# A change to a kernel

A Trainium2 kernel in raw Bass. Each change is traced through the code before it is run; then its result is given, and at the end why.

## The inputs

From the reference program:

~~~python
kernel_name = 'mk_decoder_preln_d4_seqx_r4_181b19'
~~~

The reference program's inputs, by name, type and shape:

~~~text
x: float32 [2, 512, 256]
ctx_1024: float32 [2, 1024, 256]
fside_BxSxS2_0: float32 [2, 512, 1024]
mask_BxS2_if1: int32 [2, 1024]
mask_BxSxS2_ik1: int32 [2, 512, 1024]
L0_attn_ln1_w: float32 [256]
L0_attn_ln1_b: float32 [256]
L0_attn_conv_w: float32 [256, 1, 4]
L0_attn_conv_b: float32 [256]
L0_attn_qk_w: float32 [256, 256]
L0_attn_v_w: float32 [256, 256]
L0_attn_g_w: float32 [256, 256]
L0_attn_g_b: float32 [256]
L0_attn_o_w: float32 [256, 256]
L0_attn_onorm_w: float32 [256]
L0_attn_onorm_b: float32 [256]
L0_attn_gamma_attn: float32 [16, 1, 1]
L0_attn_ln2_w: float32 [256]
L0_attn_ln2_b: float32 [256]
L0_attn_gate_w: float32 [1024, 256]
L0_attn_up_w: float32 [1024, 256]
L0_attn_down_w: float32 [256, 1024]
L0_attn_gamma1: float32 [256]
L0_attn_gamma2: float32 [256]
L0_ffn_A: float32 [6, 100, 16]
L0_ffn_B: float32 [6, 16, 256]
L0_ffn_w_gate: float32 [256, 6]
L0_ffn_wt_w: float32 [256, 256]
L0_ffn_wt_b: float32 [256]
L0_ffn_wd_w: float32 [256, 256]
L0_ffn_wd_b: float32 [256]
L0_ffn_scale: float32 [1]
L1_attn_time_mix_k: float32 [256]
L1_attn_time_mix_v: float32 [256]
L1_attn_time_mix_r: float32 [256]
L1_attn_W_k: float32 [256, 256]
L1_attn_W_v: float32 [256, 256]
L1_attn_W_r: float32 [256, 256]
L1_attn_W_o: float32 [256, 256]
L1_attn_time_decay: float32 [256]
L1_attn_time_first: float32 [256]
L1_xattn_W0: float32 [256, 256]
L1_xattn_W1: float32 [256, 256]
L1_ffn_w1: float32 [1024, 256]
L1_ffn_b1: float32 [1024]
L1_ffn_w2: float32 [256, 1024]
L1_ffn_b2: float32 [256]
L2_attn_w_qkv: float32 [3072, 256]
L2_attn_w_proj: float32 [256, 1024]
L2_attn_b_proj: float32 [256]
L2_xattn_wq_k: float32 [256, 256]
L2_xattn_wq_b: float32 [256]
L2_xattn_wk_k: float32 [256, 256]
L2_xattn_wk_b: float32 [256]
L2_xattn_wv_k: float32 [256, 256]
L2_xattn_wv_b: float32 [256]
L2_xattn_wo_k: float32 [256, 256]
L2_xattn_wo_b: float32 [256]
L2_ffn_Win: float32 [256, 64]
L2_ffn_bin_: float32 [64]
L2_ffn_W1: float32 [64, 16]
L2_ffn_b1: float32 [64, 16]
L2_ffn_W2: float32 [64, 16]
L2_ffn_b2: float32 [64]
L2_ffn_Wout: float32 [64, 256]
L2_ffn_bout: float32 [256]
L3_attn_W_attn: float32 [256, 768]
L3_attn_b_attn: float32 [768]
L3_attn_W_proj: float32 [256, 256]
L3_attn_b_proj: float32 [256]
L3_attn_temperature: float32 [1]
L3_xattn_Wq: float32 [1024, 256]
L3_xattn_bq: float32 [1024]
L3_xattn_Wk: float32 [1024, 256]
L3_xattn_bk: float32 [1024]
L3_xattn_Wv: float32 [1024, 256]
L3_xattn_bv: float32 [1024]
L3_xattn_Wo: float32 [256, 1024]
L3_xattn_bo: float32 [256]
L3_ffn_W1: float32 [1024, 256]
L3_ffn_b1: float32 [1024]
L3_ffn_W2: float32 [256, 1024]
L3_ffn_b2: float32 [256]
~~~

## The kernel

This version passes the check below. Parts that the changes do not touch are left out, as marked.

~~~python
from contextlib import ExitStack
import concourse.bass as bass
import concourse.mybir as mybir
import numpy as np
from concourse.alu_op_type import AluOpType as OP
ACT = mybir.ActivationFunctionType
AX = mybir.AxisListType
F32 = mybir.dt.float32
# ... lines 9 to 14 stand in the diff
K = 1024
DC = D // P
FF = 1024
FC = FF // P
# ... lines 19 to 22 left out
FMIN = float(np.finfo(np.float32).min)
FEPS = float(np.finfo(np.float32).eps)
ROUND = 12582912.0
FX = 4096.0
# ... lines 27 to 32 stand in the diff
          "L1_attn_time_mix_k", "L1_attn_time_mix_v", "L1_attn_time_mix_r", "L1_attn_time_decay",
          "L1_attn_time_first", "L1_ffn_b2", "L2_attn_b_proj", "L2_xattn_wo_b", "L2_ffn_bout",
          "L3_attn_b_proj", "L3_xattn_bo", "L3_ffn_b2"]
VEC1024 = ["L1_ffn_b1", "L2_ffn_b1", "L3_ffn_b1"]
# ... lines 37 to 61 left out
    def up(self):
        self.line.n += self.line.step
        return self.line.sem, self.line.step
def view(t, off, *dims):
    n = int(np.prod(dims))
    ap = t[:, off:off + n]
    if len(dims) == 1:
        return ap
    names = "abcd"[:len(dims)]
    pat = "p (" + " ".join(names) + ") -> p " + " ".join(names)
    return ap.rearrange(pat, **{k: v for k, v in zip(names[1:], dims[1:])})
def half(n):
    return slice(n * S, (n + 1) * S)
class Kernel:
    LINES = dict(pe=24, dve=36, act=30, pool=16, dma=26)
    def __init__(self, nc, ctx, aps):
        self.nc, self.a = nc, aps
        self.pe, self.dve, self.act, self.pool, self.sp = nc.tensor, nc.vector, nc.scalar, nc.gpsimd, nc.sync
        self.lines = {e: [Line(ctx.enter_context(nc.semaphore(f"{e}_{i}")), 16 if e == "dma" else 1)
                          for i in range(n)] for e, n in self.LINES.items()}
        self.turn = dict.fromkeys(self.LINES, 0)
        self.stage_end = Signal(Line(ctx.enter_context(nc.semaphore("stage_end")), 1))
        self.stages = 0
        def sb(name, cols, dt=F32):
            return ctx.enter_context(nc.sbuf_tensor(name, [P, cols], dt))
        self.X = view(sb("resid", DC * NT), 0, DC, NT)
        self.Hn = view(sb("normed", DC * NT), 0, DC, NT)
        self.ctxK = view(sb("ctx_keys", 16 * D), 0, 16, D)
# ... lines 90 to 96 stand in the diff
        self.one = sb("mean_matrix", P)
        self.ones = sb("ones_matrix", P)
        self.iden = sb("identity", P)
        self.small = sb("small", 256)
        const = sb("constants", 3)
        self.eps, self.ln15, self.e9 = (const[:, j:j + 1] for j in range(3))
        self.ps = ctx.enter_context(nc.psum_tensor("ps", [P, 4096], F32))
    def signals(self, engine, n):
        lines = self.lines[engine]
        out = []
        for _ in range(n):
            out.append(Signal(lines[self.turn[engine] % len(lines)]))
            self.turn[engine] += 1
        return out
    def slot(self, i):
        return self.ps[:, i * 1024:(i + 1) * 1024]
    def bank(self, i):
        return self.ps[:, i * S:(i + 1) * S]
    def col(self, name, c=0):
        return self.vec[:, VCOL[name] + c:VCOL[name] + c + 1]
    def fence(self):
        self.stages += 1
        for e in (self.pe, self.dve, self.act, self.pool):
            e.drain().then_inc(*self.stage_end.up())
        for e in (self.pe, self.dve, self.act, self.pool, self.sp):
            e.wait_ge(*self.stage_end(4 * self.stages))
class Norm:
    def __init__(self, k, src, dst, sq, tmp, slots, w=None, b=None, put=None):
# ... lines 125 to 127 left out
        self.squared, self.logged, self.rstd = k.signals("act", 3)
# ... lines 129 to 144 left out
    def scalar(self, act):
        tmp = self.tmp
        for n in range(B):
            act.wait_ge(*self.centred(n + 1))
            act.activation(self.sq[:, :, half(n)], self.dst[:, :, half(n)], ACT.Square).then_inc(*self.squared.up())
# ... lines 150 to 156 stand in the diff
        k, dst = self.k, self.dst
        for w in free:
            dve.wait_ge(*w)
        for n in range(B):
            dve.wait_ge(*self.mean_done(n + 1))
            for c in range(DC):
                op = dve.tensor_tensor(dst[:, c, half(n)], self.src[:, c, half(n)], self.mean[:, half(n)], OP.subtract)
            op.then_inc(*self.centred.up())
        n_scaled = 0
        for n in range(B):
            dve.wait_ge(*self.rstd(n + 1))
            for c in range(DC):
                final = dst[:, c, half(n)] if self.put is None else self.put(c, n)
                if self.w is None:
                    op = dve.tensor_tensor(final, dst[:, c, half(n)], self.tmp[:, half(n)], OP.mult)
                    continue
                dve.tensor_tensor(dst[:, c, half(n)], dst[:, c, half(n)], self.tmp[:, half(n)],
                                  OP.mult).then_inc(*self.scaled.up())
                n_scaled += 1
                dve.wait_ge(*self.scaled(n_scaled))
                op = dve.tensor_scalar(final, dst[:, c, half(n)], k.col(self.w, c), k.col(self.b, c), OP.mult, OP.add)
            op.then_inc(*self.out.up())
def group(pe, ps, wT, src, kts, m, waits=()):
    for n in range(B):
        if waits:
            pe.wait_ge(*waits[n])
        for kt in range(kts):
            mm = pe.matmul(ps[:, half(n)], wT[:, kt, m * P:(m + 1) * P], src[:, kt, half(n)],
                           start=kt == 0, stop=kt == kts - 1)
    return mm
def l0_attn(k):
    a, A, Bt, w = k.a, k.WA, k.WB, k.work
    W = {n: view(A, i * 512, 2, 256) for i, n in enumerate(("qk", "v", "g", "o"))}
    Wg, Wu, Wd = view(A, 2048, 2, FF), view(A, 4096, 2, FF), view(A, 6144, FC, D)
    cosT, blk = view(Bt, 0, 2, S), view(Bt, 1024, P)
    tmp, sq, hin = view(w, 0, NT), view(w, K, 2, NT), view(w, 3 * K, 2, NT)
# ... lines 193 to 195 left out
    kk, v, gate = view(w, 7 * K, 2, NT), view(w, 9 * K, 2, NT), view(w, 11 * K, 2, NT)
# ... lines 197 to 200 left out
    norm = [tmp, view(w, 16 * K, NT)]
    kr, out, ao, x2 = xc, v, gate, hin
    h2, hid = view(w, 5 * K, 2, NT), view(w, 7 * K, FC, NT)
    sil = [view(w, 15 * K, NT), view(w, 16 * K, NT)]
    ln1 = Norm(k, k.X, hin, sq, tmp, (0, 1))
    ln2 = Norm(k, hin, k.Hn, sq, tmp, (2, 3), "L0_attn_ln1_w", "L0_attn_ln1_b", put=lambda c, n: hpad[:, c, n, 3:])
    ln3 = Norm(k, ao, k.Hn, sq, tmp, (2, 3), "L0_attn_onorm_w", "L0_attn_onorm_b")
# ... lines 208 to 211 left out
    tap, decay, floored, khat, state, memory, x2_done, hidden, mlp, resid = k.signals("dve", 10)
# ... lines 213 to 217 left out
    def tensor(pe):
# ... lines 219 to 223 left out
        for m in range(DC):
            group(pe, k.slot(m), W["qk"], xcf, DC, m).then_inc(*qk.up())
        group(pe, k.slot(2), W["v"], xcf, DC, 0).then_inc(*v_.up())
# ... lines 227 to 232 left out
        group(pe, k.slot(1), W["v"], xcf, DC, 1).then_inc(*v_.up())
        for m in range(DC):
            pe.wait_ge(*(v_out(1), floored(1))[m])
            group(pe, k.slot(2 + m), W["g"], xcf, DC, m).then_inc(*g_.up())
        pe.wait_ge(*memory(12))
        for m in range(DC):
            group(pe, k.slot(m), W["o"], out, DC, m).then_inc(*o_.up())
# ... lines 240 to 242 left out
        for m in range(FC):
            if m >= 2:
                pe.wait_ge(*silu(m - 1))
            group(pe, k.slot((2, 0)[m % 2]), Wg, h2, DC, m).then_inc(*gated.up())
            if m >= 2:
                pe.wait_ge(*hidden(m - 1))
            group(pe, k.slot((3, 1)[m % 2]), Wu, h2, DC, m).then_inc(*upped.up())
        pe.wait_ge(*hidden(FC))
# ... lines 251 to 256 stand in the diff
            act.wait_ge(*qk(m + 1))
            act.activation(kk[:, m, :], k.slot(m), ACT.Copy)
            act.activation(sq[:, m, :], k.slot(m), ACT.Square).then_inc(*qk_out.up())
        act.wait_ge(*v_(1))
        act.activation(v[:, 0, :], k.slot(2), ACT.Copy).then_inc(*v_out.up())
        for m in range(DC):
            act.wait_ge(*floored(m + 1))
            act.activation(norm[m], norm[m], ACT.Ln, scale=2.0 ** 30).then_inc(*n_log.up())
# ... lines 265 to 281 stand in the diff
                act.wait_ge(*hidden(m - 1))
            act.activation(sil[m % 2], k.slot((2, 0)[m % 2]), ACT.Silu).then_inc(*silu.up())
    def vector(dve):
        ln1.vector(dve)
# ... lines 286 to 288 left out
        for c in range(DC):
            dve.tensor_scalar(xc[:, c], hpad[:, c, :, 0:S], k.col("cw0", c), k.col("L0_attn_conv_b", c),
                              OP.mult, OP.add).then_inc(*tap.up())
            for j in range(1, 4):
                dve.wait_ge(*tap(4 * c + j))
                dve.scalar_tensor_tensor(out=xc[:, c], in0=hpad[:, c, :, j:j + S], scalar=k.col(f"cw{j}", c),
                                         in1=xc[:, c], op0=OP.mult, op1=OP.add).then_inc(*tap.up())
        dve.memset(ones, 1.0).then_inc(*decay.up())
        for c in range(DC):
            dve.wait_ge(*decay(1 + 3 * c))
            dve.tensor_scalar(gam, ones, k.col("gamma", c), None, OP.mult).then_inc(*decay.up())
# ... lines 300 to 338 left out
        for c in range(DC):
            dve.scalar_tensor_tensor(out=x2[:, c, :], in0=k.Hn[:, c, :], scalar=k.col("L0_attn_gamma1", c),
                                     in1=x2[:, c, :], op0=OP.mult, op1=OP.add).then_inc(*x2_done.up())
        ln4.vector(dve)
        for m in range(FC):
            dve.wait_ge(*silu(m + 1))
            dve.wait_ge(*upped(m + 1))
            dve.tensor_tensor(hid[:, m, :], k.slot((3, 1)[m % 2]), sil[m % 2], OP.mult).then_inc(*hidden.up())
        for m in range(DC):
            dve.wait_ge(*downed(m + 1))
            dve.scalar_tensor_tensor(out=x2[:, m, :], in0=k.slot(2 + m), scalar=k.col("L0_attn_gamma2", m),
                                     in1=x2[:, m, :], op0=OP.mult, op1=OP.add).then_inc(*mlp.up())
            dve.wait_ge(*mlp(m + 1))
            dve.tensor_tensor(k.X[:, m, :], k.X[:, m, :], x2[:, m, :], OP.add).then_inc(*resid.up())
# ... lines 353 to 369 left out
def l0_xattn(k):
    w = k.work
    sq, tmp = view(w, 0, 2, NT), view(w, 2 * K, NT)
    hid = [view(w, (3 + 4 * b) * K, 8, S) for b in range(B)]
    ln = Norm(k, k.X, k.Hn, sq, tmp, (0, 1))
    scored, mixed = k.signals("pe", 2)
    (gelu,) = k.signals("act", 1)
    (resid,) = k.signals("dve", 1)
    def tensor(pe):
        ln.tensor(pe)
        for b in range(B):
            pe.wait_ge(*ln.out(b + 1))
            for k2 in range(4):
                i = 4 * b + k2
                if i >= 4:
                    pe.wait_ge(*gelu(i - 3))
                ps = k.slot((i + 2) % 4)
                for j in range(2):
                    kt = 2 * k2 + j
                    for c in range(DC):
                        mm = pe.matmul(ps[:, half(j)], k.ctxT[:, c, b * S2 + kt * P:b * S2 + (kt + 1) * P],
                                       k.Hn[:, c, half(b)], start=c == 0, stop=c == 1)
                mm.then_inc(*scored.up())
        for b in range(B):
            pe.wait_ge(*gelu(4 * b + 4 if b else 6))
            ps = k.slot(2 + b)
            for m in range(DC):
                for kt in range(8):
                    mm = pe.matmul(ps[:, half(m)], k.ctxK[:, b * 8 + kt, m * P:(m + 1) * P], hid[b][:, kt, :],
# ... lines 399 to 405 stand in the diff
            act.activation(hid[b][:, 2 * k2:2 * k2 + 2, :],
                           k.slot((i + 2) % 4).rearrange("p (a s) -> p a s", a=2),
                           ACT.Gelu_apprx_tanh).then_inc(*gelu.up())
    def vector(dve):
        ln.vector(dve)
        for b in range(B):
            dve.wait_ge(*mixed(b + 1))
            dve.tensor_tensor(k.X[:, :, half(b)], k.slot(2 + b).rearrange("p (c s) -> p c s", c=2),
                              k.X[:, :, half(b)], OP.add).then_inc(*resid.up())
# ... lines 415 to 417 left out
def l0_ffn(k):
    a, w, Bt = k.a, k.work, k.WB
# ... lines 420 to 424 left out
    sq, tmp = view(w, 0, 2, NT), view(w, 2 * K, NT)
    PT = view(w, 3 * K, E_, NT)
# ... lines 427 to 429 left out
    zb, ex, gd = view(w, 12 * K, 2, NT), view(w, 14 * K, 2, NT), view(w, 16 * K, 2, NT)
    sbias = view(k.small, 192, 2)
    TILES = NT // P
    ln = Norm(k, k.X, k.Hn, sq, tmp, (0, 1))
    (loaded,) = k.signals("dma", 1)
    token, value, logit, turn, delta, down = k.signals("pe", 6)
    exped, turned, grown, logged = k.signals("act", 4)
    token_out, value_out, pick, weighed, z_done, bias_done, guard, resid = k.signals("dve", 8)
# ... lines 438 to 442 left out
    def tensor(pe):
# ... lines 444 to 462 left out
        for it in range(TILES + 1):
            if it < TILES:
# ... lines 465 to 469 left out
                for o, lo, hi in ((0, 0, 500), (S, 500, n + E_)):
                    for c in range(DC):
                        mm = pe.matmul(ps[:, o:o + hi - lo], k.Hn[:, c, it * P:(it + 1) * P], tokg[:, c, lo:hi],
# ... lines 473 to 490 left out
                                   start=e == 0, stop=e == E_ - 1)
            mm.then_inc(*delta.up())
        pe.wait_ge(*turned(TILES))
# ... lines 494 to 499 stand in the diff
                act.wait_ge(*pick(8 * it + 8))
                if it >= 2:
                    act.wait_ge(*turn(it - 1))
                ps, s = k.slot(2 + it % 2), sm[it % 2]
                for e in range(E_):
                    o = e * L_ if e < 5 else S
                    act.activation(prob[it % 2][:, e * L_:(e + 1) * L_], ps[:, o:o + L_], ACT.Exp, scale=1.0 / 16,
                                   bias=s[:, 8 + e:9 + e], accum_out=s[:, 16 + e:17 + e]).then_inc(*exped.up())
            if it:
                j = it - 1
                act.wait_ge(*turn(j + 1))
                act.activation(PT[0:L_, :, j * P:(j + 1) * P],
                               k.slot(j % 2)[0:L_, 0:E_ * P].rearrange("p (e t) -> p e t", e=E_),
                               ACT.Copy).then_inc(*turned.up())
        act.wait_ge(*bias_done(1))
        for m in range(DC):
            act.wait_ge(*down(m + 1))
            act.activation(ex[:, m, :], k.slot(m), ACT.Exp, scale=k.col("L0_ffn_scale"),
                           bias=sbias[:, m:m + 1]).then_inc(*grown.up())
            act.wait_ge(*guard(2 * m + 2))
            act.activation(ex[:, m, :], ex[:, m, :], ACT.Ln).then_inc(*logged.up())
    def vector(dve):
# ... lines 522 to 533 left out
        for it in range(TILES):
# ... lines 535 to 539 left out
            dve.tensor_reduce(mx[:, 0:5], ps[:, 0:500].rearrange("p (e l) -> p e l", e=5), AX.X,
                              OP.max).then_inc(*pick.up())
            dve.tensor_reduce(mx[:, 5:6], ps[:, S:S + L_], AX.X, OP.max).then_inc(*pick.up())
            dve.tensor_reduce(mx[:, 6:7], gl, AX.X, OP.max).then_inc(*pick.up())
# ... lines 544 to 549 left out
            dve.tensor_reduce(m2, eq, AX.X, OP.max).then_inc(*pick.up())
# ... lines 551 to 558 left out
        for h in range(B):
            dve.wait_ge(*delta(h + 1))
            dve.tensor_tensor(zb[:, :, half(h)], k.slot(2 + h).rearrange("p (c s) -> p c s", c=2), k.Hn[:, :, half(h)],
                              OP.add).then_inc(*z_done.up())
        dve.tensor_scalar(sbias, k.vec[:, VCOL["L0_ffn_wd_b"]:VCOL["L0_ffn_wd_b"] + 2], k.col("L0_ffn_scale"), None,
                          OP.mult).then_inc(*bias_done.up())
        for m in range(DC):
# ... lines 566 to 569 left out
            dve.tensor_tensor(k.X[:, m, :], k.X[:, m, :], k.Hn[:, m, :], OP.add).then_inc(*resid.up())
            dve.wait_ge(*logged(m + 1))
            dve.wait_ge(*resid(2 * m + 1))
            dve.tensor_tensor(k.X[:, m, :], k.X[:, m, :], ex[:, m, :], OP.add).then_inc(*resid.up())
# ... lines 574 to 577 left out
def l1_attn(k):
    a, w, A, Bt = k.a, k.work, k.WA, k.WB
    W = {n: view(Bt, i * 512, 2, 256) for i, n in enumerate(("k", "v", "r", "o"))}
    hp = view(Bt, 2048, 2, B, S + 1)
    sq, tmp = view(w, 0, 2, NT), view(w, 2 * K, NT)
# ... lines 583 to 585 left out
    kk, v, r = (view(w, o * K, 2, NT) for o in (7, 9, 11))
# ... lines 587 to 594 left out
    ln = Norm(k, k.X, k.Hn, sq, tmp, (0, 1), put=lambda c, n: hp[:, c, n, 1:])
    (loaded,) = k.signals("dma", 1)
    k_, v_, r_, o_ = k.signals("pe", 4)
    k_out, v_out, r_out, uk_out, prev_exp, new_exp, old_exp, cur_exp, logged, inverse = k.signals("act", 10)
    keep, mix, peak, setup, prev, top, old, total, wkv, resid = k.signals("dve", 10)
# ... lines 600 to 602 left out
    def tensor(pe):
        ln.tensor(pe)
        pe.wait_ge(*loaded(1))
        for q, (n, done, slots) in enumerate((("k", k_, (2, 3)), ("v", v_, (0, 1)), ("r", r_, (2, 3)))):
            pe.wait_ge(*mix(4 * q + 4))
            for m in range(DC):
                if n == "r":
                    pe.wait_ge(*k_out(m + 1))
                group(pe, k.slot(slots[m]), W[n], flat[n], DC, m).then_inc(*done.up())
        pe.wait_ge(*v_out(2))
        pe.wait_ge(*wkv(12))
        for m in range(DC):
# ... lines 615 to 625 stand in the diff
        for c in range(DC):
            act.wait_ge(*prev(2 * c + 2))
            act.activation(sp[:, c], sp[:, c], ACT.Exp).then_inc(*prev_exp.up())
            act.wait_ge(*new_diff(c + 1))
# ... lines 630 to 634 left out
        for c in range(DC):
            act.wait_ge(*total(2 * c + 2))
            act.activation(uk[:, c], mx[:, c], ACT.Ln, bias=k.e9).then_inc(*logged.up())
        for c in range(DC):
            act.wait_ge(*logged(c + 1))
            act.activation(uk[:, c], uk[:, c], ACT.Exp, scale=-1.0).then_inc(*inverse.up())
    def vector(dve):
# ... lines 642 to 644 left out
        for q, n in enumerate("kvr"):
            col = VCOL["L1_attn_time_mix_" + n]
            dve.tensor_scalar(om[:, 2 * q:2 * q + 2], k.vec[:, col:col + 2], -1.0, 1.0, OP.mult,
                              OP.add).then_inc(*keep.up())
            for c in range(DC):
                dve.tensor_scalar(mixed[n][:, c], hp[:, c, :, 1:], k.col("L1_attn_time_mix_" + n, c), None,
# ... lines 651 to 660 left out
        for c in range(DC):
            if c:
                dve.wait_ge(*peak(3))
            dve.tensor_scalar(wb, ones, k.col("L1_attn_time_decay", c), None, OP.mult).then_inc(*peak.up())
# ... lines 665 to 669 left out
        for c in range(DC):
            p0, p1 = pb[:, c, :, 0:S], pb[:, c, :, 1:]
            dve.scalar_tensor_tensor(out=sp[:, c], in0=p0, scalar=k.col("L1_attn_time_decay", c), in1=p1, op0=OP.add,
                                     op1=OP.subtract).then_inc(*prev.up())
# ... lines 674 to 678 left out
            dve.tensor_tensor(so[:, c], p0, mx[:, c], OP.subtract).then_inc(*old.up())
# ... lines 680 to 705 left out
        for m in range(DC):
            dve.wait_ge(*o_(m + 1))
            dve.tensor_tensor(k.X[:, m, :], k.slot(m), k.X[:, m, :], OP.add).then_inc(*resid.up())
    def gpsimd(pool):
# ... lines 710 to 712 left out
        for c in range(DC):
            pool.tensor_tensor(sn[:, c], kb[:, c], pb[:, c, :, 1:], OP.subtract).then_inc(*new_diff.up())
            pool.wait_ge(*top(c + 1))
            pool.tensor_tensor(sc[:, c], uk[:, c], mx[:, c], OP.subtract).then_inc(*cur_diff.up())
# ... lines 717 to 729 left out
class Quantizer:
# ... lines 731 to 734 left out
    def largest(self, dve, src):
        dve.tensor_reduce(self.am, src, AX.X, OP.max, apply_absolute_value=True).then_inc(*self.done.up())
# ... lines 737 to 745 left out
    def round(self, dve, dst, tmp, src):
        dve.tensor_scalar(tmp, src, self.inv, ROUND, OP.mult, OP.add).then_inc(*self.done.up())
        dve.wait_ge(*self.done(4))
        dve.tensor_scalar(dst, tmp, ROUND, None, OP.subtract).then_inc(*self.done.up())
def l1_xattn(k):
# ... lines 751 to 763 left out
    w_ffn = [A[:, j * 2048:(j + 1) * 2048] for j in range(2)]
# ... lines 765 to 767 left out
    ln = Norm(k, k.X, u, sq, tmp, (0, 1))
# ... lines 769 to 771 left out
    masked, maxed, recip, added, resid = k.signals("dve", 5)
    cols = lambda i: [sm[:, o + i % 4:o + i % 4 + 1] for o in (0, 8, 16)]
# ... lines 774 to 779 left out
    def tensor(pe):
        ln.tensor(pe)
        pe.wait_ge(*w_in(1))
        pe.wait_ge(*ln.rstd(2))
# ... lines 784 to 838 left out
    def scalar(act):
        ln.scalar(act)
        for step in range(N + 2):
            i = step
            if i < N:
                hop, b, qt = units[i]
                if qt == 0:
                    act.wait_ge(*keyed(i // 4 + 1))
                    act.activation(key[:, :, half(b)], s_psum[key_slot(i // 4)].rearrange("p (c s) -> p c s", c=2),
                                   ACT.Copy).then_inc(*key_out.up())
# ... lines 849 to 852 left out
                act.activation(prob[i % 3], prob[i % 3], ACT.Exp, scale=-1.0, bias=nm, accum_out=su).then_inc(*exped.up())
            i = step - 1
            if 0 <= i < N:
                for hf in range(2):
# ... lines 857 to 859 left out
                    act.activation(PT[i % 2][:, 4 * hf:4 * hf + 4, :].rearrange("p k t -> p (k t)"), t_psum[hf],
                                   ACT.Copy).then_inc(*turned.up())
            i = step - 2
            if i >= 0:
# ... lines 864 to 867 left out
                act.activation(out[i % 2], o_psum, ACT.Copy, scale=cols(i)[2]).then_inc(*put.up())
    def vector(dve):
        ln.vector(dve)
        dve.wait_ge(*mask_in(1))
        dve.tensor_scalar(madd, mraw, 0.0, FMIN, OP.is_equal, OP.mult).then_inc(*masked.up())
        dve.wait_ge(*masked(1))
        for step in range(N + 3):
            if step in (4, 8):
                j = step // 4 - 1
                dve.wait_ge(*ffn_in(1))
                if j:
                    dve.wait_ge(*quant[0].done(5))
                quant[j].largest(dve, w_ffn[j])
                quant[j].scale(dve)
                quant[j].round(dve, w_int[j], A[:, 6144:8192], w_ffn[j])
            i = step
            if i < N:
                b = units[i][1]
                nm, su, rs = cols(i)
                dve.wait_ge(*scored(i + 1))
                if i >= 3:
                    dve.wait_ge(*turn(2 * (i - 3) + 2))
                if i >= 4:
                    dve.wait_ge(*exped(i - 3))
                dve.tensor_tensor_reduce(prob[i % 3], s_psum[score_slot(i)], madd[:, b, :], -1.0, BIG * 3e8, OP.add,
                                         OP.min, nm).then_inc(*maxed.up())
                dve.wait_ge(*exped(i + 1))
                if i >= 4:
                    dve.wait_ge(*put(i - 3))
                dve.reciprocal(rs, su).then_inc(*recip.up())
            i = step - 3
            if i >= 0:
                hop, b, qt = units[i]
                q0 = b * S + qt * P
                dve.wait_ge(*finished(i + 1))
                dve.tensor_tensor(u[:, :, q0:q0 + P], u[:, :, q0:q0 + P], f_psum.rearrange("p (c t) -> p c t", c=2),
                                  OP.add).then_inc(*added.up())
        dve.wait_ge(*added(N))
        dve.tensor_tensor(k.X, k.X, u, OP.add).then_inc(*resid.up())
# ... lines 907 to 914 left out
def l1_ffn(k):
    w, A, Bt = k.work, k.WA, k.WB
    W1q, W2q = (view(A, 4096 + j * K, K).bitcast(BF16) for j in range(2))
    W1v = W1q.rearrange("p (c f) -> p c f", c=2)
    W2v = W2q.rearrange("p (c f) -> p c f", c=FC)
    w_scale = [view(k.small, 200 + 4 * j, 4)[:, 1:2] for j in range(2)]
    sq, tmp = view(w, 0, 2, NT), view(w, 2 * K, NT)
# ... lines 922 to 924 left out
    hid, o = view(w, 4 * K, FC, NT), view(w, 0, 2, NT)
    am8 = view(k.small, 64, FC)
    hidq = view(w, 12 * K, 4 * K).bitcast(BF16).rearrange("p (c t) -> p c t", c=FC)
    UP = (2, 3, 0, 1)
    ln = Norm(k, k.X, k.Hn, sq, tmp, (0, 1))
    in_q, hid_q = Quantizer(k, view(k.small, 8, 4)), Quantizer(k, view(k.small, 12, 4))
    up, down = k.signals("pe", 2)
    (gelu,) = k.signals("act", 1)
    bias1, largest, rounded, bias2, scaled, resid = k.signals("dve", 6)
    def tensor(pe):
        ln.tensor(pe)
        pe.wait_ge(*in_q.done(5))
        for m in range(FC):
            if m >= 4:
                pe.wait_ge(*gelu(m - 3))
            group(pe, k.slot(UP[m % 4]), W1v, hq.rearrange("p (c t) -> p c t", c=2), DC, m).then_inc(*up.up())
        pe.wait_ge(*gelu(FC))
        for kt in range(FC):
            pe.wait_ge(*rounded(2 * kt + 2))
            for m in range(DC):
                for n in range(B):
                    mm = pe.matmul(k.slot(2 + m)[:, half(n)], W2v[:, kt, m * P:(m + 1) * P], hidq[:, kt, half(n)],
                                   start=kt == 0, stop=kt == FC - 1)
# ... lines 948 to 953 stand in the diff
            act.activation(hid[:, m, :], k.slot(UP[m % 4]), ACT.Gelu, scale=ss[:, 0:1],
                           bias=b1s[:, m:m + 1]).then_inc(*gelu.up())
    def vector(dve):
        ln.vector(dve)
        dve.wait_ge(*ln.out(2))
        in_q.largest(dve, k.Hn.rearrange("p c t -> p (c t)"))
        in_q.scale(dve)
        in_q.round(dve, hq, Bt[:, 4096:6144], k.Hn.rearrange("p c t -> p (c t)"))
        dve.tensor_tensor(ss[:, 0:1], w_scale[0], in_q.s, OP.mult).then_inc(*bias1.up())
        dve.wait_ge(*bias1(1))
        col = VCOL["L1_ffn_b1"]
        dve.tensor_scalar(b1s, k.vec[:, col:col + 8], ss[:, 0:1], None, OP.mult).then_inc(*bias1.up())
        for m in range(FC):
            dve.wait_ge(*gelu(m + 1))
            dve.tensor_reduce(am8[:, m:m + 1], hid[:, m, :], AX.X, OP.max,
                              apply_absolute_value=True).then_inc(*largest.up())
        dve.wait_ge(*largest(FC))
        hid_q.largest(dve, am8)
        hid_q.scale(dve)
        for kt in range(FC):
            tmp2 = Bt[:, (kt % 2) * K:(kt % 2 + 1) * K]
            if kt >= 2:
                dve.wait_ge(*rounded(2 * kt - 2))
            dve.tensor_scalar(tmp2, hid[:, kt, :], hid_q.inv, ROUND, OP.mult, OP.add).then_inc(*rounded.up())
            dve.wait_ge(*rounded(2 * kt + 1))
            dve.tensor_scalar(hidq[:, kt, :], tmp2, ROUND, None, OP.subtract).then_inc(*rounded.up())
        dve.tensor_tensor(ss[:, 1:2], w_scale[1], hid_q.s, OP.mult).then_inc(*bias2.up())
        dve.wait_ge(*bias2(1))
        col = VCOL["L1_ffn_b2"]
        dve.tensor_scalar(b2s, k.vec[:, col:col + 2], ss[:, 1:2], None, OP.mult).then_inc(*bias2.up())
        dve.wait_ge(*bias2(2))
        dve.wait_ge(*down(1))
        for m in range(DC):
            dve.tensor_scalar(o[:, m, :], k.slot(2 + m), ss[:, 1:2], b2s[:, m:m + 1], OP.mult,
                              OP.add).then_inc(*scaled.up())
            dve.wait_ge(*scaled(m + 1))
            dve.tensor_tensor(k.X[:, m, :], k.X[:, m, :], o[:, m, :], OP.add).then_inc(*resid.up())
# ... lines 991 to 997 left out
def l2_attn(k):
    a, w = k.a, k.work
    nh, rows, nk, G = 2, 64, S // P, MHA["L2_attn"]["groups"]
    q = [view(w, s * K, NT) for s in range(2)]
    kT = [view(w, (2 + s) * K, NT) for s in range(2)]
# ... lines 1003 to 1035 left out
    ln = Norm(k, k.X, k.Hn, view(w, 15 * K, 2, NT), view(w, 17 * K, NT), (0, 1))
# ... lines 1037 to 1039 left out
    ready, part_int, truncated, inverse, whole, turned_odd, out_int, fin_step, resid = k.signals("dve", 9)
# ... lines 1041 to 1049 left out
    def tensor(pe):
# ... lines 1051 to 1053 left out
        for step in range(-6, N + 10):
# ... lines 1055 to 1091 left out
            if step in chunk_at:
# ... lines 1093 to 1097 left out
                if what == "v":
                    for j in range(4):
                        for c in range(DC):
                            k0 = n * S + j * P
                            mm = pe.matmul(p_bank[:, j * P:(j + 1) * P], k.Hn[:, c, k0:k0 + P], W[g % 2][2][:, c, :],
                                           start=c == 0, stop=c == 1)
                else:
                    for c in range(DC):
                        mm = pe.matmul(p_bank, W[g % 2][what == "k"][:, c, :], k.Hn[:, c, half(n)], start=c == 0,
# ... lines 1107 to 1110 left out
        for n in range(B):
            for m in range(DC):
                for g in range(G):
                    mm = pe.matmul(k.bank(2 * n + m), wo[:, g, m * P:(m + 1) * P], oT[:, g, half(n)], start=g == 0,
# ... lines 1115 to 1120 stand in the diff
            i = step - 3
            if 0 <= i < N:
                act.wait_ge(*clipped(i + 1))
                if i >= 4:
# ... lines 1125 to 1142 left out
            if 0 <= i < N and i % 2 == 0:
# ... lines 1144 to 1148 left out
                act.activation(PT[j % 2][:, :, :, qt * P:(qt + 1) * P],
                               t_bank[0].bitcast(I16).rearrange("p (h k t) -> p h k t", h=nh, t=P), ACT.Identity,
                               scale=1.0 / FX, bias=back).then_inc(*turned_even.up())
# ... lines 1152 to 1158 left out
        for x in range(4):
            n, m = x // 2, x % 2
            act.wait_ge(*final(x + 1))
            act.activation(fy[:, x], k.bank(x), ACT.Identity, bias=b_fx[:, m:m + 1]).then_inc(*fin.up())
            act.activation(fsign[:, x], k.bank(x), ACT.Sign, bias=b_fx[:, m:m + 1]).then_inc(*fin_sign.up())
    def vector(dve):
        dve.memset(back, -float(OFFSET) / FX).then_inc(*ready.up())
        dve.tensor_copy(iden16, k.iden[:, :]).then_inc(*ready.up())
        col = VCOL["L2_attn_b_proj"]
        dve.tensor_scalar(b_fx, k.vec[:, col:col + 2], FX, None, OP.mult).then_inc(*ready.up())
# ... lines 1169 to 1266 left out
def thin_heads(k, name):
# ... lines 1268 to 1281 left out
    bias = [view(k.WB, (1 + z) * S, S) for z in range(2)]
# ... lines 1283 to 1313 left out
    ln = Norm(k, k.X, k.Hn, view(w, 4 * K, 2, NT), view(w, 6 * K, NT), (0, 1))
# ... lines 1315 to 1317 left out
    q_plain, rest1, low, tempered, neg, values, zeroed, maxed, inverse, weighed, turned_dve, put, resid = \
# ... lines 1319 to 1331 left out
    def sync(sp):
        sp.dma_start(k.extra[:, 0:2048], a["w_" + name]).then_inc(*loaded.up())
# ... lines 1334 to 1336 left out
        if grouped:
            sp.dma_start(G, a["group"].rearrange("b (q p) k -> p b q k", p=P)).then_inc(*field.up())
# ... lines 1339 to 1341 left out
        for m in range(DC):
            for which, scr, dst in (("q", scr_q, QP), ("k", scr_k, KP)):
# ... lines 1344 to 1347 left out
                sp.wait_ge(*low(parts_of(m, which)))
# ... lines 1349 to 1357 left out
    def tensor(pe):
# ... lines 1359 to 1454 left out
        for m in range(DC):
            group(pe, k.slot(2 + m), W[3], oT, DC, m).then_inc(*final.up())
    def scalar(act):
        ln.scalar(act)
        for x, (m, which, t0) in enumerate(CHUNKS):
            z = x % 3
            if which == "k":
                act.wait_ge(*part(x + 1))
                if x >= 3:
                    act.wait_ge(*low(x - 2))
                act.activation(rest[2 * z], k.slot(x % 4)[:, 0:S], ACT.Identity,
                               bias=bqk[:, 2 + m:3 + m]).then_inc(*k_plain.up())
            act.wait_ge(*plain(x))
            act.activation((QP if which == "q" else KP)[:, 0, m, t0:t0 + S], rest[2 * z], ACT.Copy).then_inc(*hi.up())
        act.wait_ge(*zeroed(2))
        for step in range(N + 8):
            j = step // 8 if step % 8 == 6 else -1
            if step == 0 or (step % 8 == 6 and j < H - 1):
# ... lines 1473 to 1477 left out
                act.activation(vh[j % 2][:, :, 0:dh], v[:, :, j * dh:(j + 1) * dh], ACT.Copy).then_inc(*picked.up())
# ... lines 1479 to 1487 left out
            if 0 <= i < N and i % 4 == 3:
# ... lines 1489 to 1492 left out
                act.activation(partial[u % 2], o_psum[0], ACT.Copy).then_inc(*gathered.up())
            i = step - 4
            if 0 <= i < N and not on_vector(i):
                n = n_keys(i)
                for o in range(0, n, S):
# ... lines 1498 to 1502 left out
                    act.activation(PT[i // 4 % 2][:, o // P:o // P + nt, i % 4 * P:(i % 4 + 1) * P],
                                   t_psum[e % 2][:, 0:nt * P].rearrange("p (k t) -> p k t", t=P),
                                   ACT.Copy).then_inc(*turned_act.up())
        for m in range(DC):
            act.wait_ge(*finished(m + 1))
            act.activation(oT[:, m, :], k.slot(m), ACT.Copy).then_inc(*fin.up())
    def vector(dve):
        if not grouped:
            dve.reciprocal(rt, k.col("L3_attn_temperature")).then_inc(*tempered.up())
# ... lines 1512 to 1516 left out
        for x, (m, which, t0) in enumerate(CHUNKS):
# ... lines 1518 to 1520 left out
            if which == "q":
                dve.wait_ge(*part(x + 1))
                if x >= 3:
                    dve.wait_ge(*low(x - 2))
# ... lines 1525 to 1527 left out
            dve.tensor_tensor(r, y, dst[:, 0, m, t0:t0 + S], OP.subtract).then_inc(*rest1.up())
            dve.wait_ge(*middle(x + 1))
            dve.tensor_tensor(dst[:, 2, m, t0:t0 + S], r, dst[:, 1, m, t0:t0 + S], OP.subtract).then_inc(*low.up())
# ... lines 1531 to 1540 left out
        dve.wait_ge(*low(len(CHUNKS)))
# ... lines 1542 to 1590 left out
        for m in range(DC):
            dve.wait_ge(*final(m + 1))
            dve.scalar_tensor_tensor(out=k.X[:, m, :], in0=k.slot(2 + m),
                                     scalar=k.col(name + ("_wo_b" if grouped else "_b_proj"), m), in1=k.X[:, m, :],
                                     op0=OP.add, op1=OP.add).then_inc(*resid.up())
    def gpsimd(pool):
        if not grouped:
            pool.memset(k.WB[:, 2 * K:6 * K], 0.0).then_inc(*cleared.up())
# ... lines 1599 to 1610 left out
        else:
            pool.wait_ge(*field(1))
            for head in range(H):
# ... lines 1614 to 1617 left out
                pool.tensor_scalar(bias[z], rel, slope[z], 1.0, OP.mult, OP.mult).then_inc(*biased.up())
# ... lines 1619 to 1623 left out
def l2_xattn(k):
    thin_heads(k, "L2_xattn")
def l3_attn(k):
    thin_heads(k, "L3_attn")
def l2_ffn(k):
# ... lines 1629 to 1631 left out
    s, hid, g2 = view(w, 3 * K, NT), view(w, 4 * K, FC, NT), view(w, 12 * K, NT)
    ln = Norm(k, k.X, k.Hn, view(w, 0, 2, NT), view(w, 2 * K, NT), (0, 1))
    (loaded,) = k.signals("dma", 1)
    gate, up, down, out = k.signals("pe", 4)
    gate_out, relu, down_out = k.signals("act", 3)
    (resid,) = k.signals("dve", 1)
# ... lines 1638 to 1642 left out
    def tensor(pe):
# ... lines 1644 to 1658 left out
        pe.wait_ge(*relu(FC))
# ... lines 1660 to 1662 left out
        mm.then_inc(*down.up())
# ... lines 1664 to 1668 left out
    def scalar(act):
        ln.scalar(act)
        act.wait_ge(*gate(1))
        act.activation(s[0:M], k.slot(2)[0:M], ACT.Identity, bias=k.col("L2_ffn_bin_")[0:M]).then_inc(*gate_out.up())
        for m in range(FC):
            act.wait_ge(*up(m + 1))
            act.activation(hid[:, m, :], k.slot((3 + m) % 4), ACT.Relu, bias=k.col("L2_ffn_b1", m)).then_inc(*relu.up())
        act.wait_ge(*down(1))
        act.activation(g2[0:M], k.slot(3)[0:M], ACT.Identity, bias=k.col("L2_ffn_b2")[0:M]).then_inc(*down_out.up())
    def vector(dve):
        ln.vector(dve)
        for m in range(DC):
            dve.wait_ge(*out(m + 1))
            dve.scalar_tensor_tensor(out=k.X[:, m, :], in0=k.slot(m), scalar=k.col("L2_ffn_bout", m), in1=k.X[:, m, :],
                                     op0=OP.add, op1=OP.add).then_inc(*resid.up())
# ... lines 1684 to 1687 left out
class Ternary:
# ... lines 1689 to 1692 left out
    def vector(self, dve, src, dst, tmp):
        n = P * 2048
        dve.tensor_reduce(self.am, src, AX.X, OP.add, apply_absolute_value=True).then_inc(*self.done.up())
        dve.wait_ge(*self.over_all(1))
        dve.tensor_scalar(self.s, self.al, 1.0 / n, 1e-8, OP.mult, OP.max).then_inc(*self.done.up())
        dve.wait_ge(*self.done(2))
        dve.reciprocal(self.inv, self.s).then_inc(*self.done.up())
        dve.wait_ge(*self.done(3))
        dve.tensor_scalar(tmp, src, self.inv, ROUND, OP.mult, OP.add).then_inc(*self.done.up())
        dve.wait_ge(*self.done(4))
        dve.tensor_scalar(tmp, tmp, ROUND, 1.0, OP.subtract, OP.min).then_inc(*self.done.up())
        dve.wait_ge(*self.done(5))
        dve.tensor_scalar(dst, tmp, -1.0, None, OP.max).then_inc(*self.done.up())
# ... lines 1706 to 1708 left out
def l3_xattn(k):
# ... lines 1710 to 1718 left out
    w_ffn = [k.WB[:, 2560 + 2048 * j:2560 + 2048 * (j + 1)] for j in range(2)]
# ... lines 1720 to 1738 left out
    ln = Norm(k, k.X, k.Hn, view(w, 12 * K, 2, NT), view(w, 14 * K, NT), (0, 1))
    tern = [Ternary(k, view(k.small, 200 + 4 * j, 4)) for j in range(2)]
# ... lines 1741 to 1743 left out
    q_out, v_out, maxed, inverse, turned_1, resid = k.signals("dve", 6)
# ... lines 1745 to 1747 left out
    def sync(sp):
        for g in range(G):
# ... lines 1750 to 1753 left out
            if g == 1:
                sp.dma_start(causal, a["causal"]).then_inc(*consts_in.up())
                sp.dma_start(wo, a["wo_L3_xattn"]).then_inc(*consts_in.up())
                sp.dma_start(k.WB[:, 2560:6656], a["w_l3_ffn"]).then_inc(*ffn_in.up())
    def tensor(pe):
# ... lines 1759 to 1821 left out
        for m in range(DC):
            group(pe, k.slot(m), wo, oT, G, m).then_inc(*final.up())
    def scalar(act):
        ln.scalar(act)
        for step in range(-6, N + 8):
            i = step - 8
            if 0 <= i < N and i % nk == nk - 1:
                j = i // nk
                act.wait_ge(*pv(j + 1))
                act.activation(oT[:, j // B, half(j % B)], o_bank, ACT.Copy).then_inc(*gathered.up())
            i = step - 1
            if 0 <= i < N:
                n = n_keys(i)
                for h in range(nh):
# ... lines 1836 to 1838 left out
                    act.activation(prob[i % NP][:, h, 0:n], prob[i % NP][:, h, 0:n], ACT.Exp, scale=-1.0,
                                   bias=minmax[i % 4][:, h:h + 1],
                                   accum_out=sums[i % 4][:, h:h + 1]).then_inc(*exped.up())
            if step - 1 in chunk_at:
                x = chunk_at[step - 1]
                g, what, n, _ = CHUNKS[x]
                if what == "k":
# ... lines 1846 to 1848 left out
                    act.activation(kT[g % 2][:, half(n)], p_bank, ACT.Identity,
                                   bias=weights[g % 2][:, 897:898]).then_inc(*k_out.up())
            i = step - 3
            if 0 <= i < N:
# ... lines 1853 to 1856 left out
                act.activation(PT[j % 2][:, 0, 0:nt, qt * P:(qt + 1) * P],
                               t_bank[0][:, 0:nt * P].rearrange("p (k t) -> p k t", t=P),
                               ACT.Copy).then_inc(*turned_0.up())
    def vector(dve):
        ln.vector(dve)
        for step in range(-6, N + 4):
# ... lines 1863 to 1872 left out
                    dve.tensor_tensor_reduce(prob[i % NP][:, h, 0:n], s_bank[i % 2][:, h, 0:n], causal[:, S - n:S], -1.0,
                                             BIG * 3e8, OP.add, OP.min, minmax[i % 4][:, h:h + 1]).then_inc(*maxed.up())
            if step in (6, 14):
                j = int(step == 14)
# ... lines 1877 to 1883 stand in the diff
                if i >= 4:
                    dve.wait_ge(*weighed(2 * i - 6))
                dve.reciprocal(recip[i % 4], sums[i % 4]).then_inc(*inverse.up())
            if step - 1 in chunk_at:
# ... lines 1888 to 1911 left out
        for m in range(DC):
            dve.wait_ge(*final(m + 1))
            dve.scalar_tensor_tensor(out=k.X[:, m, :], in0=k.slot(m), scalar=k.col("L3_xattn_bo", m),
                                     in1=k.X[:, m, :], op0=OP.add, op1=OP.add).then_inc(*resid.up())
    def gpsimd(pool):
        for step in range(N + 2):
            if step in (6, 14):
                tern[int(step == 14)].gpsimd(pool)
# ... lines 1920 to 1926 left out
    sync(k.sp)
    tensor(k.pe)
    scalar(k.act)
    vector(k.dve)
# ... lines 1931 to 1969 stand in the diff
        x_in, ctx_in = k.signals("dma", 2)
        (consts,) = k.signals("dve", 1)
        k.sp.dma_start(k.vec[:, :], a["vecs"]).then_inc(*x_in.up())
        k.sp.dma_start(k.iden[:, :], a["ident"]).then_inc(*x_in.up())
        k.sp.dma_start(k.X, a["xT"].rearrange("(c p) t -> p c t", p=P)).then_inc(*x_in.up())
# ... lines 1975 to 1981 left out
            e.wait_ge(*x_in(3))
            e.wait_ge(*consts(5))
        for s in stages:
# ... lines 1985 to 1992 stand in the diff
def kxm(w):
    k, m = w.shape
    return np.ascontiguousarray(w.reshape(k // P, P, m).transpose(1, 0, 2))
# ... lines 1996 to 2000 left out
def lay_out(i):
    f = np.float32
    o = {}
    o["xT"] = np.ascontiguousarray(i["x"].reshape(NT, D).T)
# ... lines 2005 to 2042 left out
    o["group"] = np.ascontiguousarray(i["fside_BxSxS2_0"])
# ... lines 2044 to 2093 left out
~~~

## The check

Each version is built for the chip and then run in the instruction-level simulator with its race detector on. The run must end, and the outputs must be finite and agree with the reference within bounds. A version can fail by a data race, a semaphore race, a deadlock, NaN or inf, wrong values, a read of memory that it has not written, or a refusal by the build. The simulator fills memory that was never written with NaN and refuses most reads of bytes that still belong to an earlier tile.

## Change 1, to the kernel above

~~~diff
--- before.py
+++ after.py
@@ -9,6 +9,7 @@
 BF16 = mybir.dt.bfloat16
 I32 = mybir.dt.int32
 I16 = mybir.dt.int16
+F32R = mybir.dt.float32r
 B, S, D, S2 = 2, 512, 256, 1024
 NT = B * S
 P = 128
@@ -27,6 +28,7 @@
 FXMAX = 8 * FX - 1
 HALF = 0.49998
 OFFSET = 256
+LN_EXP = "natural_log_exp_and_others"
 VEC256 = ["L0_attn_ln1_w", "L0_attn_ln1_b", "L0_attn_conv_b", "L0_attn_g_b", "L0_attn_onorm_w",
           "L0_attn_onorm_b", "L0_attn_ln2_w", "L0_attn_ln2_b", "L0_attn_gamma1", "L0_attn_gamma2",
           "cw0", "cw1", "cw2", "cw3", "gamma", "L0_ffn_wd_b",
@@ -90,7 +92,6 @@
         self.ctxT = view(sb("ctx_feat", DC * B * S2), 0, DC, B * S2)
         self.WA = sb("arena_a", 8192)
         self.WB = sb("arena_b", 8192)
-        self.work = sb("work", 19 * 1024)
         self.wst = [sb("head_weights", 3 * DC * P + P + 8), sb("head_weights_2", 3 * DC * P + P + 8)]
         self.extra = sb("extra", 2048)
         self.vec = sb("vecs", NVEC)
@@ -150,7 +151,6 @@
         for n in range(B):
             act.wait_ge(*self.var_done(n + 1))
             act.activation(tmp[:, half(n)], self.var[:, half(n)], ACT.Ln, bias=self.k.eps).then_inc(*self.logged.up())
-        for n in range(B):
             act.wait_ge(*self.logged(n + 1))
             act.activation(tmp[:, half(n)], tmp[:, half(n)], ACT.Exp, scale=-0.5).then_inc(*self.rstd.up())
     def vector(self, dve, free=()):
@@ -251,6 +251,7 @@
         for m in range(DC):
             group(pe, k.slot(2 + m), Wd, hid, FC, m).then_inc(*downed.up())
     def scalar(act):
+        act.preload_act_table_set(LN_EXP)
         ln1.scalar(act)
         ln2.scalar(act)
         for m in range(DC):
@@ -265,17 +266,20 @@
         for m in range(DC):
             act.wait_ge(*n_log(m + 1))
             act.activation(norm[m], norm[m], ACT.Exp, scale=-0.5, bias=k.ln15).then_inc(*n_inv.up())
+        act.preload_act_table(ACT.Sigmoid)
         act.wait_ge(*v_(2))
         act.activation(v[:, 1, :], k.slot(1), ACT.Copy).then_inc(*v_out.up())
         for m in range(DC):
             act.wait_ge(*g_(m + 1))
             act.activation(gate[:, m, :], k.slot(2 + m), ACT.Sigmoid,
                            bias=k.col("L0_attn_g_b", m)).then_inc(*g_out.up())
+        act.preload_act_table_set(LN_EXP)
         for m in range(DC):
             act.wait_ge(*o_(m + 1))
             act.activation(ao[:, m, :], k.slot(m), ACT.Copy).then_inc(*o_out.up())
         ln3.scalar(act)
         ln4.scalar(act)
+        act.preload_act_table(ACT.Silu)
         for m in range(FC):
             act.wait_ge(*gated(m + 1))
             if m >= 2:
@@ -399,7 +403,9 @@
                                    start=kt == 0, stop=kt == 7)
             mm.then_inc(*mixed.up())
     def scalar(act):
+        act.preload_act_table_set(LN_EXP)
         ln.scalar(act)
+        act.preload_act_table(ACT.Gelu_apprx_tanh)
         for i in range(8):
             act.wait_ge(*scored(i + 1))
             b, k2 = divmod(i, 4)
@@ -494,6 +500,7 @@
         for m in range(DC):
             group(pe, k.slot(m), WD, zb, DC, m, [z_done(1), z_done(2)]).then_inc(*down.up())
     def scalar(act):
+        act.preload_act_table_set(LN_EXP)
         ln.scalar(act)
         for it in range(TILES + 1):
             if it < TILES:
@@ -615,11 +622,13 @@
             group(pe, k.slot(m), W["o"], so.rearrange("p c b s -> p c (b s)"), DC, m).then_inc(*o_.up())
     def scalar(act):
         ln.scalar(act)
+        act.preload_act_table(ACT.Sigmoid)
         for dst, func, done, out, slots in ((kk, ACT.Copy, k_, k_out, (2, 3)), (v, ACT.Copy, v_, v_out, (0, 1)),
                                             (r, ACT.Sigmoid, r_, r_out, (2, 3))):
             for m in range(DC):
                 act.wait_ge(*done(m + 1))
                 act.activation(dst[:, m, :], k.slot(slots[m]), func).then_inc(*out.up())
+        act.preload_act_table_set(LN_EXP)
         act.wait_ge(*k_out(2))
         for c in range(DC):
             act.activation(uk[:, c], kb[:, c], ACT.Identity, bias=k.col("L1_attn_time_first", c)).then_inc(*uk_out.up())
@@ -948,6 +957,7 @@
         mm.then_inc(*down.up())
     def scalar(act):
         ln.scalar(act)
+        act.preload_act_table(ACT.Gelu)
         act.wait_ge(*bias1(2))
         for m in range(FC):
             act.wait_ge(*up(m + 1))
@@ -1115,6 +1125,7 @@
                                    stop=g == G - 1)
                 mm.then_inc(*final.up())
     def scalar(act):
+        act.preload_act_table_set(LN_EXP)
         ln.scalar(act)
         act.wait_ge(*ready(3))
         for step in range(-6, N + 12):
@@ -1877,7 +1888,7 @@
                 if j:
                     dve.wait_ge(*tern[0].done(6))
                 dve.wait_ge(*ffn_in(1))
-                tern[j].vector(dve, w_ffn[j], w_ffn[j], k.extra[:, 0:2048])
+                tern[j].vector(dve, w_ffn[j], k.tern[:, 2048 * j:2048 * (j + 1)], k.extra[:, 0:2048])
             i = step - 2
             if 0 <= i < N:
                 dve.wait_ge(*exped(2 * i + 2))
@@ -1931,39 +1942,77 @@
     gpsimd(k.pool)
 def l3_ffn(k):
     w = k.work
-    W1 = k.WB[:, 2560:4608].rearrange("p (c f) -> p c f", c=2)
-    W2 = k.WB[:, 4608:6656].rearrange("p (c f) -> p c f", c=FC)
-    hid = view(w, 4 * K, FC, NT)
+    W1 = k.tern[:, 0:2048].rearrange("p (c f) -> p c f", c=2)
+    W2 = k.tern[:, 2048:4096].rearrange("p (c f) -> p c f", c=FC)
+    parts = k.scope.enter_context(k.nc.sbuf_tensor("parts", [P, 10 * K], F32R))
+    xhi, xlo = view(parts, 0, 2, NT), view(parts, 2 * K, 2, NT)
+    hid = [view(k.WA, j * K, NT) for j in range(3)]
+    hhi = [view(parts, (4 + j) * K, NT) for j in range(3)]
+    hlo = [view(parts, (7 + j) * K, NT) for j in range(3)]
     ln = Norm(k, k.X, k.Hn, view(w, 0, 2, NT), view(w, 2 * K, NT), (0, 1))
     up, down = k.signals("pe", 2)
-    (gelu,) = k.signals("act", 1)
-    (resid,) = k.signals("dve", 1)
+    x_high, gelu = k.signals("act", 2)
+    x_low, high, low, resid = k.signals("dve", 4)
     def tensor(pe):
         ln.tensor(pe)
-        for m in range(FC):
-            if m >= 4:
-                pe.wait_ge(*gelu(m - 3))
-            elif m >= 2:
-                pe.wait_ge(*ln.out(2))
-            group(pe, k.slot((m + 2) % 4), W1, k.Hn, DC, m, () if m else [ln.out(1), ln.out(2)]).then_inc(*up.up())
-        pe.wait_ge(*gelu(FC))
-        for m in range(DC):
-            group(pe, k.slot(2 + m), W2, hid, FC, m).then_inc(*down.up())
+        pe.wait_ge(*ln.rstd(2))
+        for m in range(FC + 2):
+            if m < FC:
+                if m >= 2:
+                    pe.wait_ge(*gelu(m - 1))
+                for n in range(B):
+                    if m == 0:
+                        pe.wait_ge(*x_high(n + 1))
+                    for x in (xhi, xlo):
+                        if m == 0 and x is xlo:
+                            pe.wait_ge(*x_low(n + 1))
+                        for c in range(DC):
+                            mm = pe.matmul(k.slot(2 + m % 2)[:, half(n)], W1[:, c, m * P:(m + 1) * P], x[:, c, half(n)],
+                                           start=x is xhi and c == 0, stop=x is xlo and c == 1)
+                mm.then_inc(*up.up())
+            j = m - 2
+            if j >= 0:
+                pe.wait_ge(*low(j + 1))
+                for n in range(B):
+                    for d in range(DC):
+                        for x in (hhi, hlo):
+                            mm = pe.matmul(k.slot(n)[:, half(d)], W2[:, j, d * P:(d + 1) * P], x[j % 3][:, half(n)],
+                                           start=j == 0 and x is hhi, stop=j == FC - 1 and x is hlo)
+                    if j == FC - 1:
+                        mm.then_inc(*down.up())
     def scalar(act):
         ln.scalar(act)
+        act.preload_act_table(ACT.Gelu)
+        for n in range(B):
+            act.wait_ge(*ln.out(n + 1))
+            act.activation(xhi[:, :, half(n)], k.Hn[:, :, half(n)], ACT.Copy).then_inc(*x_high.up())
         for m in range(FC):
             act.wait_ge(*up(m + 1))
-            act.activation(hid[:, m, :], k.slot((m + 2) % 4), ACT.Gelu, bias=k.col("L3_ffn_b1", m)).then_inc(*gelu.up())
+            if m >= 3:
+                act.wait_ge(*low(m - 2))
+            act.activation(hid[m % 3], k.slot(2 + m % 2), ACT.Gelu, bias=k.col("L3_ffn_b1", m)).then_inc(*gelu.up())
     def vector(dve):
         ln.vector(dve)
-        for m in range(DC):
-            dve.wait_ge(*down(m + 1))
-            dve.scalar_tensor_tensor(out=k.X[:, m, :], in0=k.slot(2 + m), scalar=k.col("L3_ffn_b2", m), in1=k.X[:, m, :],
-                                     op0=OP.add, op1=OP.add).then_inc(*resid.up())
+        for n in range(B):
+            dve.wait_ge(*x_high(n + 1))
+            dve.tensor_tensor(xlo[:, :, half(n)], k.Hn[:, :, half(n)], xhi[:, :, half(n)].bitcast(F32),
+                              OP.subtract).then_inc(*x_low.up())
+        for m in range(FC):
+            dve.wait_ge(*gelu(m + 1))
+            dve.tensor_copy(hhi[m % 3], hid[m % 3]).then_inc(*high.up())
+            dve.wait_ge(*high(m + 1))
+            dve.tensor_tensor(hlo[m % 3], hid[m % 3], hhi[m % 3].bitcast(F32), OP.subtract).then_inc(*low.up())
+        for n in range(B):
+            dve.wait_ge(*down(n + 1))
+            for d in range(DC):
+                dve.scalar_tensor_tensor(out=k.X[:, d, half(n)], in0=k.slot(n)[:, half(d)], scalar=k.col("L3_ffn_b2", d),
+                                         in1=k.X[:, d, half(n)], op0=OP.add, op1=OP.add).then_inc(*resid.up())
     tensor(k.pe)
     scalar(k.act)
     vector(k.dve)
-STAGES = [l0_attn, l0_xattn, l0_ffn, l1_attn, l1_xattn, l1_ffn, l2_attn, l2_xattn, l2_ffn, l3_attn, l3_xattn, l3_ffn]
+W19, W15, W3 = 19 * K, 15 * K, 3 * K
+STAGES = [(l0_attn, W19), (l0_xattn, W19), (l0_ffn, W19), (l1_attn, W19), (l1_xattn, W19), (l1_ffn, W19), (l2_attn, W19),
+          (l2_xattn, W19), (l2_ffn, W19), (l3_attn, W19), (l3_xattn, W15), (l3_ffn, W3)]
 def decoder(nc, a, stages):
     with ExitStack() as ctx:
         k = Kernel(nc, ctx, a)
@@ -1985,8 +2034,14 @@
             if s:
                 for e in (k.pe, k.dve, k.act, k.pool):
                     e.wait_ge(*ctx_in(2))
-            STAGES[s](k)
-            k.fence()
+            with ExitStack() as scope:
+                stage, cols = STAGES[s]
+                if stage is l3_xattn:
+                    k.tern = ctx.enter_context(nc.sbuf_tensor("ternary_weights", [P, 4096], F32R))
+                k.scope = scope
+                k.work = scope.enter_context(nc.sbuf_tensor(f"work_{s}", [P, cols], F32))
+                stage(k)
+                k.fence()
         (stored,) = k.signals("dma", 1)
         k.sp.dma_start(a["out"].rearrange("(c p) t -> p c t", p=P), k.X).then_inc(*stored.up())
         k.sp.wait_ge(*stored(1))
~~~

### Trace

1. Hunks in diff order.
 - New names `F32R` and `LN_EXP`.
 - `self.work` leaves `Kernel.__init__`.
 - `Norm.scalar`: the second `for n in range(B)` goes, so each half runs Ln, then Exp. Touches `tmp`, `var`, `logged`, `rstd`.
 - Table preloads in seven stages.
 - `l3_xattn`: Ternary output goes to `k.tern` (F32R) instead of `w_ffn[j]`.
 - `l3_ffn`: rewritten as a hi/lo split with `parts`, three rotating `hid` buffers in `WA`, up in slots 2/3, down in slots 0/1.
 - `STAGES` carries work sizes, and `decoder` allocates `tern` and `work_s` per stage.

2. Space. Old work: 19*1024*4 = 76 KiB. Stage `l3_xattn`: work 60 KiB + tern 16 KiB = 76 KiB. Stage `l3_ffn`: 12 + 16 + 40 = 68 KiB. The peak does not grow. `tern` is entered before `work_10`, so exits stay nested. The visible `l3_xattn` Norm ends at 14K+1K = 15K columns, exactly the new size; its other views are left out. In `l3_ffn`, sq takes 0..2K and tmp 2K..3K, exactly 3K.

3. Does reuse of the work region race across stages? `k.fence()` is inside the `with`: four drains increment `stage_end` and all five engines wait for `4 * self.stages`. The next stage's writes follow every compute engine's drain. Closed for the engines; cross-stage DMAs visible target WA, WB or extra, not work.

4. `tern` contents. `Ternary.vector` writes all of `dst` by `dve.tensor_scalar(dst, tmp, -1.0, None, OP.max)`, columns 0..2047 for j=0 and 2048..4095 for j=1. Its steps wait on `done`. The fence orders it before `l3_ffn`. The values -1, 0, 1 survive a narrower mantissa. Source and `extra` temporary are unchanged.

5. `l3_ffn` inputs. ACT waits `ln.out(n+1)` and writes `xhi`; DVE waits `x_high(n+1)` and writes `xlo`; PE at m=0 waits for both per half. Both matmul operands are F32R, each written by an engine instruction with an F32R output. `x is xhi and c == 0` starts each bank once and `x is xlo and c == 1` stops it: four matmuls per bank.

6. `l3_ffn` rotation. m=0, 1: up goes to slots 2, 3 with no gelu wait, and the Norm holds 0, 1. m=2: `gelu(1)` frees slot 2, then `low(1)`, then down j=0. ACT at m=3 waits `low(1)` before overwriting `hid[0]`. DVE at m=3 overwrites `hhi[0]` after `gelu(4)`, hence after `up(4)`, issued by PE at m=3; down j=0 ran on PE at m=2. The Trainium skill's TensorE page says matmuls start and complete in program order, so that read is finished. m=9: `low(8)`, j=7, both `down` increments. DVE waits `down(1)`, `down(2)`. No cycle.

7. Down accumulation: `k.slot(n)[:, half(d)]` gives four separate banks; each gets `start` only at j=0 with hhi and stop at j=7 with hlo. Up matmuls between them use banks 4..7, so no accumulation bits are cleared. Slots 0/1 are first written after `low(1)`, and PE also waits `ln.rstd(2)`, so the mean and variance reads are past.

8. Preloads: the surrounding functions match the set named (Ln/Exp, Sigmoid, Silu, Gelu). The ScalarE skill page says copy and identity sit in every set, so `Copy` after a Gelu load is served. A stage without a preload is covered by the load that the build inserts. These carry no semaphore and touch no tile.

9. Merged loop in `Norm.scalar`. Old ACT order: Ln(0), Ln(1), Exp(0), Exp(1). So `rstd(1)` implied that Ln(1) had already read `self.var[:, half(1)]`. New order: Ln(0), Exp(0), Ln(1), Exp(1). Now `rstd(1)` and what follows it, `ln.out(1)`, say nothing about Ln(1). Does any PE user reuse the Norm banks after only `out(1)`?

10. `l1_xattn` has `pe.wait_ge(*ln.rstd(2))`, and the new `l3_ffn` has the same wait. `l1_ffn` waits `in_q.done(5)`, after `ln.out(2)`. These close.

11. `l0_xattn`: `ln = Norm(k, k.X, k.Hn, sq, tmp, (0, 1))`. PE for b=0: `pe.wait_ge(*ln.out(b + 1))`, value 1, then i=0..3 with `ps = k.slot((i + 2) % 4)`: slots 2, 3, 0, 1. The gelu wait applies only for i >= 4. So at i=3, j=1 PE writes slot 1 `half(1)`, columns 1536..2047, bank 3; at i=2 it writes all of slot 0. The Norm is given just slots 0 and 1; its constructor lines are left out, but whichever of the two holds `var`, both are overwritten by i=3.

12. Chain for that write: PE <- `out(1)` <- DVE half-0 multiply <- `rstd(1)` <- ACT Exp(0). ACT's Ln(1) is issued after Exp(0) and is signalled by `logged(2)` and `rstd(2)`, not by `rstd(1)`. DVE waits `rstd(2)` only for half 1, after raising `out(1)`. PE waits for `out(2)` only at b=1. Having produced `var_done(2)` makes PE precede Ln(1), but does not put its later overwrite after it. The mean reads are safe, because DVE finished both centring passes before the multiply.

13. Could something else hold PE back? The printed `l0_xattn` tensor body has nothing between `ln.tensor(pe)` and the loop. The body of `Norm.tensor` is left out; the explicit `ln.rstd(2)` waits after it in two stages suggest it does not end with that wait. In time the overwrite follows three groups of four 512-column fp32 matmuls, so a true collision is unlikely and the values probably stay right; the ordering still does not exist.

14. Weighing: `l3_ffn`, the space and the ternary move all close. The open place is the PE write of variance bank 3 in `l0_xattn` against ACT's Ln of half 1, previously ordered by the two-loop form. A detector that works from semaphore order should report it in stage 1, before anything later. The remaining doubt is the unseen Norm tensor lines and how strict the detector is. The forecast is a data race.

Verdict before the run: it fails with a data race (chance of passing: 35 in 100).

### Result

The version failed with a data race.

~~~text
PsumBankConflict: PSUM bank conflict (core 0): PE WRITE(ps) and the earlier Activation READ(ps) both use PSUM bank 3, partitions 0-31, and nothing orders them: the earlier instruction is Activation instruction #51 and engine PE is only synchronized with Activation instructions through #50.
Prior Instruction I-675 : ACT Activation wait:S[pe_17]>=2 out=[dt.float32@work_1_set+2560:[[19456, 128], [1, 512]]] in=[dt.float32@ps_set+1536:[[4096, 128], [1, 512]], dt.float32@constants_set:[[3, 128], [1, 1]], 1, 0] func=ActivationFunctionType.Ln  update:S[act_20]++1
Current Instruction I-608 :  PE Matmult out=[dt.float32@ps_set+1536:[[4096, 128], [1, 512]]] in=[dt.float32@normed_set:[[2048, 128], [1, 512]], dt.float32@ctx_feat_set+896:[[4096, 128], [1, 128]]] start_tensor_calc=True stop_tensor_calc=False tile_size=(128, 128) tile_position=(0, 0) 
~~~

## Trying a fix

Steps 11 and 12 found this. Activation #51 is Ln of half 1, reading `ps_set+1536`; PE instruction I-608 overwrites bank 3, knowing Activation only through #50. PE must see `rstd(2)` before `l0_xattn` reuses the Norm slots. A wait at `i == 2` supplies that and keeps the merged Ln/Exp loop.

~~~diff
--- before.py
+++ after.py
@@ -388,4 +388,6 @@
                 if i >= 4:
                     pe.wait_ge(*gelu(i - 3))
+                elif i == 2:
+                    pe.wait_ge(*ln.rstd(2))
                 ps = k.slot((i + 2) % 4)
                 for j in range(2):
~~~

`rstd(2)` is raised by the Exp of half 1, which waits for `logged(2)`, so PE reaches slots 0 and 1 only after both Ln reads. The Exp needs only the variance matmuls that PE issued before the loop, so no cycle arises. No count or space changes. The remaining risk lies in later stages that the run never reached: left-out tensor lines that lean on `out(1)` alone, and the new float32r work in `l3_ffn`. A pass is likely. Chance of passing: 82 in 100.

The patched version passed the check.

The run confirms that ordering PE behind `rstd(2)` removes the reported conflict and that no other fault showed; the patched version was not run on a chip. The patch cures the fault but adds more order than needed: at `i == 2` PE writes only slot 0, and bank 3 is first written at i=3. It also waits for the Exp of half 1, where its Ln would do. The merged loop stays.

## Why change 1 failed

The rule is in the Trainium skill's PSUM page: two engines on the same bank and quadrant must be ordered. Before the change the two-loop form protected these lines, because both Ln instructions preceded the first Exp and `rstd(1)` covered both reads. The page says hardware neither arbitrates nor stalls, so on a chip a late second Ln could meet a bank collision or read an overwritten variance.

The trace in hindsight. The forecast was right, by the real cause. Steps 9, 11 and 12 decided it, and they hold.

Step 13's "three groups of four" undercounts what precedes the first bank 3 write: i=0 to 2 give 12 matmuls and i=3, j=0 gives 2 more, so 14. Its remark that values "probably stay right" is a guess.

Step 3's "cross-stage DMAs visible target WA, WB or extra, not work" rests on left-out lines, since the homes of `causal`, `wo` and `G` are not printed. Step 2 left the other views of `l3_xattn` unseen.

The message settles the doubts of steps 11 and 13: the variance of half 1 is in bank 3, and `Norm.tensor` adds no saving wait. The pass of the patched version supports the checks of `l3_ffn` in the simulator.

To carry over. When two per-half loops on one engine are merged, list what the first signal of the second loop used to imply about the other half. Then check each consumer that, after that signal alone, overwrites or reads what the other half still uses, in PSUM or in SBUF.
